# A change to a kernel

A Trainium2 kernel in raw Bass. Each change is traced through the code before it is run; then its result is given, and at the end why.

## The inputs

From the reference program:

~~~python
kernel_name = 'mk_decoder_preln_d1_seqx_r4_b667c4'
~~~

The reference program's inputs, by name, type and shape:

~~~text
x: float32 [4, 512, 256]
ctx_1024: float32 [4, 1601, 256]
L0_attn_Wz_f: float32 [256, 256]
L0_attn_bz_f: float32 [256]
L0_attn_Wh_f: float32 [256, 256]
L0_attn_bh_f: float32 [256]
L0_attn_Wz_b: float32 [256, 256]
L0_attn_bz_b: float32 [256]
L0_attn_Wh_b: float32 [256, 256]
L0_attn_bh_b: float32 [256]
L0_attn_W_out: float32 [512, 256]
L0_attn_b_out: float32 [256]
L0_xattn_Wq: float32 [256, 256]
L0_xattn_Wk: float32 [256, 256]
L0_xattn_Wv: float32 [256, 256]
L0_ffn_Wq: float32 [256, 512]
L0_ffn_bq: float32 [512]
L0_ffn_bn_gamma: float32 [64]
L0_ffn_bn_beta: float32 [64]
L0_ffn_sub_key0: float32 [32, 32]
L0_ffn_sub_key1: float32 [32, 32]
L0_ffn_expert_down: float32 [256, 256]
L0_ffn_expert_up: float32 [256, 256]
~~~

## The kernel

This version passes the check below. Parts that the changes do not touch are left out, as marked.

~~~python
import concourse.bass as bass
from concourse import mybir
from contextlib import ExitStack
F32 = mybir.dt.float32
F32R = mybir.dt.float32r
ALU = mybir.AluOpType
ACT = mybir.ActivationFunctionType
AX = mybir.AxisListType
P = 128
BATCH, SEQ, D = 4, 512, 256
TOKENS = BATCH * SEQ
TPB = SEQ // P
TILES = TOKENS // P
DC = D // P
CTX = 1601
CT = -(-CTX // P)
# ... lines 17 to 22 left out
HEADS, QD = 8, 64
HALF = QD // 2
KEYS, TOPK, EXPERTS = 32, 4, 256
QC = HEADS * QD // P
ATT_SCALE = float(D) ** -0.5
# ... lines 28 to 30 left out
    def sb(self, name, shape, dt=F32):
        return self.ctx.enter_context(self.nc.sbuf_tensor(f"{self.name}_{name}", shape, dt))
    def ps(self, name, shape, dt=F32):
        return self.ctx.enter_context(self.nc.psum_tensor(f"{self.name}_{name}", shape, dt))
    def sem(self, name):
        return self.ctx.enter_context(self.nc.semaphore(f"{self.name}_{name}"))
# ... lines 37 to 56 left out
        last = pe.matmul(out, ll, rh, start=False, stop=(i == n - 1))
    return last
def rstd_tail(dve, link, ve, root, y, t, u, rstd):
    link(dve.reciprocal(y, root))
    link(dve.tensor_tensor(t, y, y, ALU.mult))
    link(dve.scalar_tensor_tensor(out=u, in0=t, scalar=-0.5, in1=ve, op0=ALU.mult, op1=ALU.mult))
    return dve.scalar_tensor_tensor(out=rstd, in0=u, scalar=1.5, in1=y, op0=ALU.add, op1=ALU.mult)
def stage_gru(nc, keep, d):
    x_all, ident, mv2 = keep["x"], keep["ident"], keep["mv2"]
    Mh, Ml, WvTh, WvTl = keep["Mh"], keep["Ml"], keep["WvTh"], keep["WvTl"]
    q0h, q0l = keep["qT0"]
    with ExitStack() as ctx:
        st = Stage(nc, ctx, "gru")
        LEFT = keep["moments_left"]
        ZB = 3
# ... lines 72 to 83 left out
        ve, root, y0, t0, u0, rstd = (st.sb(n, [P, TILES]) for n in ("ve", "root", "y0", "t0", "u0", "rstd"))
# ... lines 85 to 89 left out
        hT = st.sb("hT", [P, 2, 2 * DC, SEQ])
        pT = st.ps("pT", [P, DC, SEQ])
        pP = st.ps("pP", [P, 4, SEQ])
        pO = st.ps("pO", [P, 2, 2, D])
# ... lines 94 to 100 left out
        ve_ready, root_ready, nbias_ready = st.sem("ve_ready"), st.sem("root_ready"), st.sem("nbias_ready")
# ... lines 102 to 104 left out
        proj_mm, gates, relu_ready, g_ready, zg_ready, h_ready = (
            st.sem(n) for n in ("proj_mm", "gates", "relu_ready", "g_ready", "zg_ready", "h_ready"))
        ve2_ready, x0_mm, x0_high, x0_low, q0_mm, q0_high = (
            st.sem(n) for n in ("ve2_ready", "x0_mm", "x0_high", "x0_low", "q0_mm", "q0_high"))
        xb_ready, out_mm, x2_ready = st.sem("xb_ready"), st.sem("out_mm"), st.sem("x2_ready")
# ... lines 110 to 112 left out
        FIRST = 6
        UNITS = 2 * DC
# ... lines 115 to 117 left out
        with nc.Block() as block:
# ... lines 119 to 163 left out
            def _(act):
# ... lines 165 to 189 left out
                for b in range(BATCH):
                    for u in range(UNITS):
                        n, way, ch = b * UNITS + u, u // DC, u % DC
                        for i in pieces_at(n):
                            act.wait_ge(ld_piece[i % RAW], 16 * (i // RAW + 1))
                            _, raw, hi, _ = pieces[i]
# ... lines 196 to 225 left out
            def _(dve):
                chained = [0]
                def link(ins):
                    chained[0] += 1
                    ins.then_inc(dve_chain, 1)
                    dve.wait_ge(dve_chain, chained[0])
# ... lines 232 to 282 left out
                def scan(b, u):
# ... lines 284 to 288 left out
                    keepg, add = c[:, n % ZB], z[:, n % ZB]
                    if u >= DC:
                        keepg, add = c[:, n % ZB, ::-1], z[:, n % ZB, ::-1]
# ... lines 292 to 356 left out
            def _(pe):
# ... lines 358 to 373 left out
                def output(b, t):
                    if t == 0:
                        pe.wait_ge(h_ready, UNITS * (b + 1))
                        if b >= 1:
                            pe.wait_ge(x2_ready, b)
                    for k in range(2 * DC):
                        last = pe.matmul(pO[:, t // 2, t % 2], hT[:, b % 2, k, t * P:(t + 1) * P], wout[:, k],
                                         start=(k == 0), stop=(k == 2 * DC - 1))
                    last.then_inc(out_mm, 1)
                def last_output(b):
                    def add(k, t):
# ... lines 385 to 441 left out
def stage_attention(nc, keep, d):
    x_all, ident, mv2, mv3 = keep["x"], keep["ident"], keep["mv2"], keep["mv3"]
# ... lines 444 to 446 left out
    KB = -(-CPAD // SEQ)
    RING = 3
    GROUPS = [range(i, min(i + 4, CT)) for i in range(0, CT, 4)]
# ... lines 450 to 479 left out
    with ExitStack() as ctx:
        st = Stage(nc, ctx, "att")
        ve, root, y0, t0, u0, rstd = (st.sb(n, [P, TILES]) for n in ("ve", "root", "y0", "t0", "u0", "rstd"))
# ... lines 483 to 495 left out
        pS = st.ps("pS", [P, KB * SEQ])
        pA = st.ps("pA", [P, SEQ])
        pR = st.ps("pR", [P, RING, SEQ])
        dve_chain, root_ready, ve_ready, xn_ready = (st.sem(n) for n in ("dve_chain", "root_ready", "ve_ready", "xn_ready"))
# ... lines 500 to 502 left out
        score_mm, max_ready, exp_ready, rinv_ready = (st.sem(n) for n in ("score_mm", "max_ready", "exp_ready", "rinv_ready"))
# ... lines 504 to 520 left out
        def half(it, which, n):
# ... lines 522 to 543 left out
        with nc.Block() as block:
            @block.sync
            def _(sp):
# ... lines 547 to 551 left out
            def _(pool):
                for m in (cTh[1], cTl[1]):
                    pool.memset(m[:, :, CTX:CPAD].bitcast(F32), 0.0).then_inc(pad_set, 1)
                for g in range(TILES):
                    for i in pieces_at(g):
                        pool.wait_ge(piece_hi, i + 1)
                        wait_context(pool, i)
                        _, raw, hi, lo = pieces[i]
                        pool.tensor_tensor(lo, raw(i % RAW), hi.bitcast(F32), ALU.subtract).then_inc(piece_lo, 1)
            @block.scalar
            def _(act):
# ... lines 563 to 577 left out
                def piece_high(i):
                    act.wait_ge(ld_piece[i % RAW], 16 * (i // RAW + 1))
                    wait_context(act, i)
                    _, raw, hi, _ = pieces[i]
                    act.activation(hi, raw(i % RAW), ACT.Copy).then_inc(piece_hi, 1)
                for g in range(TILES + 2):
                    if 0 <= g - 2 < TILES:
                        values(g - 2)
                    left = list(pieces_at(g)) if g < TILES else []
                    for it in SLOTS[g]:
                        if it[0] == "E":
# ... lines 589 to 592 left out
                            act.activation(prob[:, g % 2], pS[:, 0:CTX], ACT.Exp, bias=nmax[:, g % 2:g % 2 + 1],
                                           scale=ATT_SCALE, accum_out=rowsum[:, g % 2:g % 2 + 1]).then_inc(exp_ready, 1)
# ... lines 595 to 604 left out
            def _(dve):
                chained = [0]
                def note(ins):
                    ins.then_inc(dve_chain, 1)
                    chained[0] += 1
                    return chained[0]
                def link(ins):
                    dve.wait_ge(dve_chain, note(ins))
# ... lines 613 to 630 left out
                def output(g):
                    n = place[("O", g, 0)]
                    dve.wait_ge(bank_full, n + 1)
                    dve.tensor_tensor(x_all[:, g], pR[:, n % RING, 0:D], x_all[:, g], ALU.add).then_inc(bank_free, 1)
# ... lines 635 to 638 left out
                def row_max(g):
                    h = g % 2
                    for j in range(KB):
                        for it in lows(g, j):
                            low(it)
                        dve.wait_ge(score_mm, KB * g + j + 1)
# ... lines 645 to 650 left out
                    dve.tensor_scalar(nmax[:, h:h + 1], tmax[:, h:h + 1], -ATT_SCALE, None, ALU.mult).then_inc(max_ready, 1)
                left = range(keep["moments_left"] * TPB, TILES)
# ... lines 653 to 658 left out
                dve.tensor_scalar(ve[:, TPB:], mv2[:, TPB:, 1], LN_EPS, None, ALU.add).then_inc(ve_ready, 1)
                for g in range(TILES + 2):
# ... lines 661 to 675 left out
                    if g == 0:
                        dve.wait_ge(root_ready, 1)
# ... lines 678 to 680 left out
                    if g == TPB + 1:
                        dve.wait_ge(x3_ready, TPB)
                        dve.tensor_scalar(ve[:, 0:TPB], mv3[:, 0:TPB, 1], LN_EPS, None, ALU.add).then_inc(ve_ready, 1)
                    if g == TILES - 1:
                        dve.wait_ge(root_ready, 2)
# ... lines 686 to 688 left out
            def _(pe):
                def scores(g):
                    b, t = g // TPB, g % TPB
                    if b >= 1:
                        pe.wait_ge(bank_free, place[("Q", b, DC - 1)] + 1)
                    if b >= 1 and t == 0:
                        pe.wait_ge(piece_lo, PIECES * b)
                        pe.wait_ge(pad_set, 2)
                    if g >= 1:
                        pe.wait_ge(exp_ready, g)
                    for j in range(KB):
                        for it in between_scores(g, j):
                            item(it)
                        a, e = j * SEQ, min((j + 1) * SEQ, CPAD)
                        split_products(pe, pS[:, a:e], [
                            (tuple(q[:, k, t * P:(t + 1) * P] for q in qT[b % 2]),
                             (cTh[b % 2][:, k, a:e], cTl[b % 2][:, k, a:e])) for k in range(DC)]).then_inc(score_mm, 1)
                def item(it):
# ... lines 707 to 728 left out
                    elif kind == "Q":
                        pe.wait_ge(bank_free, place[("X", a, DC - 1)] + 1)
# ... lines 731 to 748 left out
                for g in range(TILES + 2):
                    if g < TILES:
                        scores(g)
                    for it in SLOTS[g]:
                        if it[0] not in "ES" and it not in early(g):
                            item(it)
def stage_ffn(nc, keep, d):
    x_all, ident, mv3 = keep["x"], keep["ident"], keep["mv3"]
    wqh, wql = keep["wqh"], keep["wql"]
# ... lines 758 to 766 stand in the diff
    QS = BATCH * QC
    ES = BATCH * DC
    with ExitStack() as ctx:
        st = Stage(nc, ctx, "ffn")
        down = st.sb("down", [P, DC, D])
        dnh, dnl = (st.sb(n, [P, DC, D], F32R) for n in ("dnh", "dnl"))
        up = st.sb("up", [P, DC, D])
        bq = st.sb("bq", [P, QC])
# ... lines 775 to 811 stand in the diff
        pK = pN = st.ps("pK", [P, SEQ])
        pB = st.ps("pB", [P, SEQ])
        def query_bank(n):
            return pO[:, n % 4] if n % 4 < 2 else pS[:, n % 4 - 2]
        def expert_bank(m):
            return pO[:, m % 4] if m % 4 < 2 else pT[:, m % 4 - 2]
        ld_down, ld_small, ld_key, ld_up = st.sem("ld_down"), st.sem("ld_small"), st.sem("ld_key"), st.sem("ld_up")
        zeroed, pair_ready, const_ready, dve_chain = (st.sem(n) for n in ("zeroed", "pair_ready", "const_ready", "dve_chain"))
        ve_ready, root_ready, down_high, down_low = (st.sem(n) for n in ("ve_ready", "root_ready", "down_high", "down_low"))
        keyn_ready, key_mm, key_ready = st.sem("keyn_ready"), st.sem("key_mm"), st.sem("key_ready")
        xn_ready, xT_mm, xTh_ready, xTl_ready = (st.sem(n) for n in ("xn_ready", "xT_mm", "xTh_ready", "xTl_ready"))
# ... lines 823 to 844 stand in the diff
            elif n < FIRST_ACT:
                eng.wait_ge(q_ready_pool, QC * (n - FIRST_POOL) + chunks)
            else:
                eng.wait_ge(q_ready_act, QC * (n - FIRST_ACT) + chunks)
# ... lines 849 to 857 stand in the diff
                sp.dma_start(bq[:], d["fbq"]).then_inc(ld_small, 16)
                sp.dma_start(affine[:], d["bn"]).then_inc(ld_small, 16)
                sp.dma_start(down[:], d["downT"].rearrange("(k p) n -> p k n", p=P)).then_inc(ld_down, 16)
# ... lines 861 to 868 stand in the diff
                    sp.wait_ge(y_ready, i + 1)
                    sp.dma_start(o[i], x_all[:, i]).then_inc(stored, 16)
                sp.wait_ge(stored, 16 * TILES)
# ... lines 872 to 902 stand in the diff
                    if i < LASTS:
                        outer(pool, i, 0, HEADS // 2).then_inc(prod_ready, 1)
                        pool.wait_ge(prod_ready, i + 1)
                        last = prod[:, i % PB, 0, EXPERTS - 1:EXPERTS]
# ... lines 907 to 919 stand in the diff
                        last = act.activation(xTs[b][0][:, k], pT[:, k], ACT.Copy)
                    last.then_inc(xTh_ready, 1)
                act.wait_ge(ld_small, 32)
                for b in range(BATCH):
                    for j in range(QC):
                        n = b * QC + j
                        act.wait_ge(query_mm, n + 1)
                        act.activation(qT[:, j, b * SEQ:(b + 1) * SEQ], query_bank(n), ACT.Identity,
                                       bias=bq[:, j:j + 1]).then_inc(query_read, 1)
# ... lines 929 to 940 stand in the diff
                        act.activation(q, q, ACT.Identity, scale=bn[:, 0:1], bias=bn[:, 1:2])\
                            .then_inc(q_ready_act, 1)
                def squared(n):
                    if n >= 1:
                        act.wait_ge(norm_mm, n)
                    for c in range(QC):
# ... lines 947 to 994 stand in the diff
                chained = [0]
                def note(ins):
                    ins.then_inc(dve_chain, 1)
                    chained[0] += 1
                    return chained[0]
                def need(count):
                    dve.wait_ge(dve_chain, count)
                def link(ins):
                    need(note(ins))
# ... lines 1004 to 1011 left out
                def low(b):
                    dve.wait_ge(xTh_ready, b)
                    for k in range(DC):
                        last = dve.tensor_tensor(xTs[b][1][:, k], pT[:, k], xTs[b][0][:, k].bitcast(F32), ALU.subtract)
# ... lines 1016 to 1022 stand in the diff
                link(dve.tensor_reduce(ku[:], keysq[:], AX.X, ALU.add))
                dve.tensor_scalar(k2[:], ku[:], NORM_EPS ** 2, None, ALU.max).then_inc(ve_ready, 1)
                for b in range(BATCH):
                    for j in range(QC):
                        n = b * QC + j
                        dve.wait_ge(query_read, n + 1)
                        last = dve.bn_stats(stats[:, n], qT[:, j, b * SEQ:(b + 1) * SEQ])
                        if j == 1 and b + 1 < BATCH:
                            low(b + 1)
# ... lines 1032 to 1040 stand in the diff
                    if b == 1:
                        dve.wait_ge(key_mm, 1)
                        dve.tensor_copy(keyT[:], pK[:, 0:P]).then_inc(key_ready, 1)
                link(last)
                dve.bn_aggr(mv[:], stats[:]).then_inc(mv_ready, 1)
                dve.wait_ge(avg_mm, 1)
                dve.tensor_scalar(avg[:, 1:2], pB[:, 1:2], BN_EPS, None, ALU.add)
# ... lines 1048 to 1056 stand in the diff
                def normed(n):
                    for c in range(QC):
                        q = qT[:, c, n * COLS:(n + 1) * COLS]
# ... lines 1060 to 1147 stand in the diff
                    dve.wait_ge(weight_mm, i - PB + 1)
                    a = note(outer(dve, i, 0, 1))
# ... lines 1150 to 1204 stand in the diff
                    pe.wait_ge(xn_ready, b)
                    if b >= 2:
# ... lines 1207 to 1212 left out
                def expert_product(m):
                    b, c = m // DC, m % DC
                    if m < 2:
                        pe.wait_ge(query_read, QS - 3 + m)
                    elif m < 4:
                        pe.wait_ge(xTl_ready, BATCH - 1)
                    else:
                        pe.wait_ge(gelu_ready, m - 3)
                    split_products(pe, expert_bank(m), [
                        ((dnh[:, k, c * P:(c + 1) * P], dnl[:, k, c * P:(c + 1) * P]), (xTs[b][0][:, k], xTs[b][1][:, k]))
                        for k in range(DC)]).then_inc(expert_mm, 1)
                def norms(n):
                    pe.wait_ge(sq_ready, n + 1)
                    if n >= 1:
                        pe.wait_ge(n2_ready, n)
                    for t in range(PER):
                        for c in range(QC):
                            a = t * HALVES + 4 * c
                            last = pe.matmul(pN[:, a:a + 4], sq[:, c, t * P:(t + 1) * P], group_of[:], start=True, stop=True)
                    last.then_inc(norm_mm, 1)
                def scores(i):
                    wait_query(pe, i // PER, QC)
                    if i >= 2:
                        pe.wait_ge(s_ready, i - 1)
                    for c in range(QC):
                        last = pe.matmul(pS[:, i % 2, c * P:(c + 1) * P], qT[:, c, i * P:(i + 1) * P], keyT[:],
                                         start=True, stop=True)
                    last.then_inc(score_mm, 1)
# ... lines 1241 to 1262 stand in the diff
                        pe.wait_ge(xTl_ready, b)
                    for j in range(QC):
# ... lines 1265 to 1272 left out
                    if b == 1:
                        pe.wait_ge(keyn_ready, 1)
                        pe.transpose(pK[:, 0:P], keyn[:], ident[:]).then_inc(key_mm, 1)
# ... lines 1276 to 1280 left out
                for m in range(1, 3):
                    expert_product(m)
# ... lines 1283 to 1316 stand in the diff
        keep = {"x": st.sb("x", [P, TILES, D]), "ident": st.sb("ident", [P, P]), "mv2": st.sb("mv2", [P, TILES, 2]),
                "mv3": st.sb("mv3", [P, TILES, 2]), "moments_left": BATCH - 2}
        for n in ("Mh", "Ml", "WvTh", "WvTl"):
            keep[n] = st.sb(n, [P, DC, D], F32R)
# ... lines 1321 to 1363 left out
~~~

## The check

Each version is built for the chip and then run in the instruction-level simulator with its race detector on. The run must end, and the outputs must be finite and agree with the reference within bounds. A version can fail by a data race, a semaphore race, a deadlock, NaN or inf, wrong values, a read of memory that it has not written, or a refusal by the build. The simulator fills memory that was never written with NaN and refuses most reads of bytes that still belong to an earlier tile.

## Change 1, to the kernel above

~~~diff
--- before.py
+++ after.py
@@ -758,9 +758,11 @@
     PER = 2
     GROUPS = TILES // PER
     HALVES = 2 * HEADS
-    ROW = KEYS + TOPK
-    ABOVE = 8.0
+    PAD = TOPK
+    ROW = KEYS + PAD
+    ABOVE = 3.0e38
     FIRSTS = EXPERTS // KEYS
+    NEAR = KEYS + FIRSTS
     COLS = PER * P
     WEIGH, SUM = 5, 3
     PB = 3
@@ -775,37 +777,35 @@
         affine = st.sb("affine", [P, 2])
         key = st.sb("key", [P, P])
         keysq, keyn, keyT = st.sb("keysq", [P, P]), st.sb("keyn", [P, P]), st.sb("keyT", [P, P])
-        k2, kroot, ky, kt, ku, kinv = (st.sb(n, [P, 1]) for n in ("k2", "kroot", "ky", "kt", "ku", "kinv"))
+        k2, ku, kinv = (st.sb(n, [P, 1]) for n in ("k2", "ku", "kinv"))
         pair = st.sb("pair", [P, P])
         group_of = st.sb("group_of", [P, 4])
-        ve, root, y0, t0, u0, rstd = (st.sb(n, [P, TILES]) for n in ("ve", "root", "y0", "t0", "u0", "rstd"))
+        mhalf = st.sb("mhalf", [P, 1])
+        ve, rstd = (st.sb(n, [P, TILES]) for n in ("ve", "rstd"))
         xn = st.sb("xn", [P, 2, TPB, D])
         xTs = [keep["xT0"]] + [[st.sb(f"xT{b}{n}", [P, DC, SEQ], F32R) for n in "hl"] for b in range(1, BATCH)]
         qT = st.sb("qT", [P, QC, TOKENS])
         gT = st.sb("gT", [P, DC, TOKENS])
         stats = st.sb("stats", [P, QS, 6])
         mv, avg = st.sb("mv", [P, 2]), st.sb("avg", [P, 2])
-        nmean, diff, bve, broot, by, bt, bu, brstd = (
-            st.sb(n, [P, 1]) for n in ("nmean", "diff", "bve", "broot", "by", "bt", "bu", "brstd"))
+        nmean, diff, bve, brstd = (st.sb(n, [P, 1]) for n in ("nmean", "diff", "bve", "brstd"))
         bn = st.sb("bn", [P, 2])
         sq = st.sb("sq", [P, QC, COLS])
-        n2, nroot, ny, nt, nu, ninv = (st.sb(n, [P, 2, PER * HALVES]) for n in ("n2", "nroot", "ny", "nt", "nu", "ninv"))
-        s = st.sb("s", [P, 2, PER, HALVES, ROW])
-        picked = st.sb("picked", [P, PER, HALVES, ROW])
+        n2, ninv = (st.sb(n, [P, 2, PER * HALVES]) for n in ("n2", "ninv"))
+        s = st.sb("s", [P, 2, PER, HEADS, 2 * ROW])
+        picked = st.sb("picked", [P, PER, HEADS, 2 * ROW])
         top = st.sb("top", [P, 2, PER, HALVES, 2 * TOPK])
-        e = st.sb("e", [P, 2, PER, HALVES, KEYS])
-        etop = st.sb("etop", [P, 2, PER, HALVES, TOPK])
-        total = st.sb("total", [P, PER, HEADS, 2])
-        inv = st.sb("inv", [P, PER, HEADS, 2])
-        both = st.sb("both", [P, PER * HEADS])
-        raw1 = st.sb("raw1", [P, PER * HEADS, FIRSTS])
-        sum1, rest, restn = (st.sb(n, [P, PER, HEADS]) for n in ("sum1", "rest", "restn"))
+        ttop = st.sb("ttop", [P, 2, PER * HALVES, TOPK])
+        e = st.sb("e", [P, 2, PER, HEADS, NEAR])
+        total = st.sb("total", [P, PER * HEADS, 2])
+        inv = st.sb("inv", [P, PER * HEADS, 2])
+        near = st.sb("near", [P, 2, PER * HEADS, NEAR])
+        share = st.sb("share", [P, PER * HEADS, FIRSTS])
+        own = st.sb("own", [P, PER])
         first = st.sb("first", [P, 2, PER, HEADS, FIRSTS])
-        second = st.sb("second", [P, 2, PER, HEADS, KEYS])
         clamped = st.sb("clamped", [P, 2, PER])
         prod = st.sb("prod", [P, PB, HEADS, EXPERTS])
         hT = st.sb("hT", [P, 2, DC, P])
-        y = st.sb("y", [P, 2, D])
         pT = pW = st.ps("pT", [P, DC, SEQ])
         pO = st.ps("pO", [P, 2, SEQ])
         pS = st.ps("pS", [P, 2, SEQ])
@@ -823,22 +823,19 @@
         query_mm, query_read, expert_mm, gelu_ready = (
             st.sem(n) for n in ("query_mm", "query_read", "expert_mm", "gelu_ready"))
         mv_ready, avg_mm, bn_ready = st.sem("mv_ready"), st.sem("avg_mm"), st.sem("bn_ready")
-        sq_ready, norm_mm, n2_ready, nroot_ready = (
-            st.sem(n) for n in ("sq_ready", "norm_mm", "n2_ready", "nroot_ready"))
+        sq_ready, norm_mm, n2_ready, ninv_ready = (
+            st.sem(n) for n in ("sq_ready", "norm_mm", "n2_ready", "ninv_ready"))
         q_ready_dve, q_ready_pool, q_ready_act = (st.sem(n) for n in ("q_ready_dve", "q_ready_pool", "q_ready_act"))
-        score_mm, s_ready, top_ready, e_ready, etop_ready = (
-            st.sem(n) for n in ("score_mm", "s_ready", "top_ready", "e_ready", "etop_ready"))
-        weights_ready, prod_ready, prod_done, part_ready, weight_mm, h_ready, out_mm = (
-            st.sem(n) for n in ("weights_ready", "prod_ready", "prod_done", "part_ready", "weight_mm", "h_ready", "out_mm"))
-        out_read, y_ready, stored = st.sem("out_read"), st.sem("y_ready"), st.sem("stored")
-        ADD = WEIGH + 2
-        POOL_ADDS = TILES - WEIGH
+        score_mm, s_ready, scaled, top_ready, e_ready, ttop_ready, etop_ready, picked_ready = (
+            st.sem(n) for n in ("score_mm", "s_ready", "scaled", "top_ready", "e_ready", "ttop_ready", "etop_ready",
+                                "picked_ready"))
+        weights_ready, prod_ready, prod_done, weight_mm, h_ready, out_mm = (
+            st.sem(n) for n in ("weights_ready", "prod_ready", "prod_done", "weight_mm", "h_ready", "out_mm"))
+        part_pool, part_dve = st.sem("part_pool"), st.sem("part_dve")
+        y_ready, stored = st.sem("y_ready"), st.sem("stored")
         FIRST_POOL, FIRST_ACT = 2, 4
-        LEFT = TILES - WEIGH + 1
         LASTS = TILES - PER
         SHARE = 5
-        FOLDED = (4, 2)
-        FOLD_AT = (12, 13)
         def wait_query(eng, n, chunks):
             if n < FIRST_POOL:
                 eng.wait_ge(q_ready_dve, QC * n + chunks)
@@ -849,9 +846,10 @@
         def outer(eng, i, a, b):
             n, t = i // PER, i % PER
             shape = [P, b - a, FIRSTS, KEYS]
+            second = near[:, n % 2, t * HEADS + a:t * HEADS + b, 0:KEYS]
             return eng.tensor_tensor(prod[:, i % PB, a:b].rearrange("p h (i j) -> p h i j", j=KEYS),
                                      first[:, n % 2, t, a:b].unsqueeze(3).broadcast_to(shape),
-                                     second[:, n % 2, t, a:b].unsqueeze(2).broadcast_to(shape), ALU.mult)
+                                     second.unsqueeze(2).broadcast_to(shape), ALU.mult)
         with nc.Block() as block:
             @block.sync
             def _(sp):
@@ -861,8 +859,8 @@
                 sp.wait_ge(zeroed, 1)
                 for h in range(2):
                     for half in range(2):
-                        q = (2 * h + half) * HALF
-                        sp.dma_start(key[q:q + HALF, q:q + HALF], d["keys"][half]).then_inc(ld_key, 16)
+                        r, q = (2 * h + 1 - half) * HALF, (2 * h + half) * HALF
+                        sp.dma_start(key[r:r + HALF, q:q + HALF], d["keys"][half]).then_inc(ld_key, 16)
                 sp.dma_start(up[:], d["up"].rearrange("(c p) n -> p c n", p=P)).then_inc(ld_up, 16)
                 o = d["out"].rearrange("b (t p) d -> (b t) p d", p=P)
                 for i in range(TILES):
@@ -872,31 +870,51 @@
             @block.gpsimd
             def _(pool):
                 pool.memset(key[:], 0.0).then_inc(zeroed, 1)
+                pool.memset(mhalf[:], -0.5).then_inc(const_ready, 1)
+                def inverse_root(out, value):
+                    return pool.tensor_tensor(out, value, mhalf[:].broadcast_to([P, out.shape[1]]), ALU.pow)
+                pool.wait_ge(const_ready, 1)
+                pool.wait_ge(ve_ready, 1)
+                inverse_root(rstd[:, TPB:], ve[:, TPB:]).then_inc(root_ready, 1)
                 pool.memset(pair[:], 0.0).then_inc(pair_ready, 1)
                 pool.memset(group_of[:], 0.0).then_inc(const_ready, 1)
                 for n, off in enumerate((0, QD, -QD)):
                     pool.wait_ge(pair_ready, n + 1)
                     pool.affine_select(out=pair[:], in_=pair[:], compare_op=ALU.not_equal, fill=0.5, base=off,
                                        pattern=[[-1, P]], channel_multiplier=1).then_inc(pair_ready, 1)
-                pool.wait_ge(const_ready, 1)
+                pool.wait_ge(ve_ready, 2)
+                inverse_root(kinv[:], k2[:]).then_inc(root_ready, 1)
+                pool.wait_ge(root_ready, 2)
+                pool.wait_ge(const_ready, 2)
                 pool.wait_ge(pair_ready, 4)
                 for q in range(4):
-                    pool.memset(group_of[q * HALF:(q + 1) * HALF, q:q + 1], 1.0).then_inc(const_ready, 1)
-                pool.wait_ge(const_ready, 5)
-                pool.memset(s[:, :, :, :, KEYS:ROW], ABOVE).then_inc(const_ready, 1)
+                    pool.memset(group_of[q * HALF:(q + 1) * HALF, q ^ 1:(q ^ 1) + 1], 1.0).then_inc(const_ready, 1)
+                pool.wait_ge(const_ready, 6)
+                pool.memset(s[:, :, :, :, 0:PAD], ABOVE).then_inc(const_ready, 1)
+                pool.memset(s[:, :, :, :, 2 * ROW - PAD:], ABOVE).then_inc(const_ready, 1)
+                pool.wait_ge(ve_ready, 3)
+                inverse_root(brstd[:], bve[:]).then_inc(root_ready, 1)
                 pool.wait_ge(bn_ready, 1)
                 for n in range(FIRST_POOL, FIRST_ACT):
                     for c in range(QC):
                         q = qT[:, c, n * COLS:(n + 1) * COLS]
                         pool.tensor_scalar(q, q, bn[:, 0:1], bn[:, 1:2], ALU.mult, ALU.add).then_inc(q_ready_pool, 1)
-                def add_output(i):
-                    pool.wait_ge(out_read, i + 1)
-                    pool.tensor_tensor(x_all[:, i], y[:, i % 2], x_all[:, i], ALU.add).then_inc(y_ready, 1)
-                for i in range(TILES):
+                def inverse_norms(n):
+                    pool.wait_ge(n2_ready, n + 1)
+                    inverse_root(ninv[:, n % 2], n2[:, n % 2]).then_inc(ninv_ready, 1)
+                def scale(i):
                     n, t = i // PER, i % PER
-                    if t == 0:
-                        for j in range(max(i - ADD, 0), i - ADD + PER):
-                            add_output(j)
+                    pool.wait_ge(s_ready, i + 1)
+                    pool.wait_ge(ninv_ready, n + 1)
+                    if n >= 2:
+                        pool.wait_ge(weights_ready, n - 1)
+                    by = ninv[:, n % 2, t * HALVES:(t + 1) * HALVES].rearrange("p (h s) -> p h s", s=2)
+                    pool.tensor_tensor(e[:, n % 2, t, :, 0:KEYS], s[:, n % 2, t, :, PAD:ROW],
+                                       by[:, :, 0:1].broadcast_to([P, HEADS, KEYS]), ALU.mult)
+                    pool.tensor_tensor(e[:, n % 2, t, :, KEYS:NEAR], s[:, n % 2, t, :, ROW:ROW + FIRSTS],
+                                       by[:, :, 1:2].broadcast_to([P, HEADS, FIRSTS]), ALU.mult).then_inc(scaled, 1)
+                def products(i):
+                    n, t = i // PER, i % PER
                     pool.wait_ge(weights_ready, n + 1)
                     if i >= PB:
                         pool.wait_ge(weight_mm, i - PB + 1)
@@ -907,13 +925,20 @@
                         pool.tensor_tensor(last, last, clamped[:, n % 2, t:t + 1], ALU.add).then_inc(prod_done, 1)
                         outer(pool, i, HEADS // 2, HEADS).then_inc(prod_done, 1)
                     else:
-                        outer(pool, i, SHARE, HEADS).then_inc(part_ready, 1)
-                for i in range(TILES - ADD, POOL_ADDS):
-                    add_output(i)
+                        outer(pool, i, SHARE, HEADS).then_inc(part_pool, 1)
+                inverse_norms(0)
+                scale(0)
+                scale(1)
+                inverse_norms(1)
+                for n in range(GROUPS):
+                    for t in range(PER):
+                        if n + 1 < GROUPS:
+                            scale(PER * (n + 1) + t)
+                        products(PER * n + t)
+                    if n + 2 < GROUPS:
+                        inverse_norms(n + 2)
             @block.scalar
             def _(act):
-                act.wait_ge(ve_ready, 1)
-                act.activation(root[:, TPB:], ve[:, TPB:], ACT.Sqrt).then_inc(root_ready, 1)
                 def high(b):
                     act.wait_ge(xT_mm, b)
                     for k in range(DC):
@@ -929,12 +954,8 @@
                         if j == 1 and b + 1 < BATCH:
                             high(b + 1)
                     if b == 0:
-                        act.wait_ge(ve_ready, 2)
-                        act.activation(kroot[:], k2[:], ACT.Sqrt).then_inc(root_ready, 1)
                         act.wait_ge(ld_down, 16)
                         act.activation(dnh[:], down[:], ACT.Copy).then_inc(down_high, 1)
-                act.wait_ge(ve_ready, 3)
-                act.activation(broot[:], bve[:], ACT.Sqrt).then_inc(root_ready, 1)
                 def normed(n):
                     for c in range(QC):
                         q = qT[:, c, n * COLS:(n + 1) * COLS]
@@ -947,48 +968,51 @@
                         wait_query(act, n, c + 1)
                         last = act.activation(sq[:, c], qT[:, c, n * COLS:(n + 1) * COLS], ACT.Square)
                     last.then_inc(sq_ready, 1)
-                def norm_root(n):
-                    act.wait_ge(n2_ready, n + 1)
-                    act.activation(nroot[:, n % 2], n2[:, n % 2], ACT.Sqrt).then_inc(nroot_ready, 1)
+                def gelu(m):
+                    b, c = m // DC, m % DC
+                    act.wait_ge(expert_mm, m + 1)
+                    act.activation(gT[:, c, b * SEQ:(b + 1) * SEQ], expert_bank(m), ACT.Gelu).then_inc(gelu_ready, 1)
+                def take_scores(i):
+                    act.wait_ge(score_mm, i + 1)
+                    if i >= 2 * PER:
+                        act.wait_ge(picked_ready, i - 2 * PER + 1)
+                        act.wait_ge(scaled, i - 2 * PER + 1)
+                    act.activation(s[:, (i // PER) % 2, i % PER, :, PAD:2 * ROW - PAD],
+                                   pS[:, i % 2].rearrange("p (h k) -> p h k", k=2 * KEYS), ACT.Copy).then_inc(s_ready, 1)
                 def exponentials(i):
                     n, t = i // PER, i % PER
-                    act.wait_ge(s_ready, i + 1)
-                    if n >= 2:
-                        act.wait_ge(weights_ready, n - 1)
-                    act.activation(e[:, n % 2, t], s[:, n % 2, t, :, 0:KEYS], ACT.Exp).then_inc(e_ready, 1)
+                    act.wait_ge(scaled, i + 1)
+                    act.activation(e[:, n % 2, t], e[:, n % 2, t], ACT.Exp).then_inc(e_ready, 1)
+                def top_exponentials(n):
+                    act.wait_ge(ttop_ready, n + 1)
+                    act.activation(ttop[:, n % 2], ttop[:, n % 2], ACT.Exp).then_inc(etop_ready, 1)
                 def read_output(i):
                     act.wait_ge(out_mm, i + 1)
-                    if i >= 2:
-                        act.wait_ge(y_ready, i - 1)
-                    act.activation(y[:, i % 2], pO[:, i % 2, 0:D], ACT.Copy).then_inc(out_read, 1)
-                for n in range(2):
-                    squared(n)
-                    norm_root(n)
+                    act.activation(x_all[:, i], pO[:, i % 2, 0:D], ACT.Copy).then_inc(y_ready, 1)
+                for m in range(3):
+                    gelu(m)
+                take_scores(0)
+                take_scores(1)
+                squared(0)
+                squared(1)
+                for m in range(3, ES):
+                    gelu(m)
                 squared(2)
                 for n in range(GROUPS):
-                    if n >= 1 and n + 1 < GROUPS:
-                        if n + 1 >= FIRST_ACT:
-                            normed(n + 1)
-                        if n + 1 > 2:
-                            squared(n + 1)
                     for t in range(PER):
                         i = PER * n + t
+                        if 2 <= i + 1 < TILES:
+                            take_scores(i + 1)
                         exponentials(i)
-                        if t == 0 and i - WEIGH - 1 >= 0:
+                        if t == PER - 1:
+                            top_exponentials(n)
+                        if t == 0 and 3 <= n + 2 < GROUPS:
+                            if n + 2 >= FIRST_ACT:
+                                normed(n + 2)
+                            squared(n + 2)
+                        if i - WEIGH - 1 >= 0:
                             read_output(i - WEIGH - 1)
-                    act.wait_ge(top_ready, 2 * PER * (n + 1))
-                    act.activation(etop[:, n % 2], top[:, n % 2, :, :, TOPK:], ACT.Exp).then_inc(etop_ready, 1)
-                    if n >= 1 and n + 1 < GROUPS:
-                        norm_root(n + 1)
-                    if PER * n - WEIGH >= 0:
-                        read_output(PER * n - WEIGH)
-                    if n == 0:
-                        for m in range(ES):
-                            b, c = m // DC, m % DC
-                            act.wait_ge(expert_mm, m + 1)
-                            act.activation(gT[:, c, b * SEQ:(b + 1) * SEQ], expert_bank(m), ACT.Gelu)\
-                                .then_inc(gelu_ready, 1)
-                for i in range(TILES - WEIGH - 1, POOL_ADDS):
+                for i in range(TILES - WEIGH - 1, TILES):
                     read_output(i)
             @block.vector
             def _(dve):
@@ -1016,7 +1040,6 @@
                     last.then_inc(xTl_ready, 1)
                 dve.tensor_scalar(ve[:, TPB:], mv3[:, TPB:, 1], LN_EPS, None, ALU.add).then_inc(ve_ready, 1)
                 dve.wait_ge(root_ready, 1)
-                link(rstd_tail(dve, link, ve[:, TPB:], root[:, TPB:], y0[:, TPB:], t0[:, TPB:], u0[:, TPB:], rstd[:, TPB:]))
                 normalise(1)
                 dve.wait_ge(ld_key, 64)
                 link(dve.tensor_tensor(keysq[:], key[:], key[:], ALU.mult))
@@ -1032,9 +1055,7 @@
                             if b + 2 < BATCH:
                                 normalise(b + 2)
                     if b == 0:
-                        dve.wait_ge(ve_ready, 2)
                         dve.wait_ge(root_ready, 2)
-                        link(rstd_tail(dve, link, k2[:], kroot[:], ky[:], kt[:], ku[:], kinv[:]))
                         dve.tensor_scalar(keyn[:], key[:], kinv[:], None, ALU.mult).then_inc(keyn_ready, 1)
                         dve.wait_ge(down_high, 1)
                         dve.tensor_tensor(dnl[:], down[:], dnh[:].bitcast(F32), ALU.subtract).then_inc(down_low, 1)
@@ -1048,9 +1069,7 @@
                 dve.tensor_scalar(nmean[:], pB[:, 0:1], -1.0, None, ALU.mult)
                 link(dve.tensor_tensor(diff[:], mv[:, 0:1], pB[:, 0:1], ALU.subtract))
                 dve.tensor_scalar(bve[:], diff[:], diff[:], avg[:, 1:2], ALU.mult, ALU.add).then_inc(ve_ready, 1)
-                dve.wait_ge(ve_ready, 3)
                 dve.wait_ge(root_ready, 3)
-                link(rstd_tail(dve, link, bve[:], broot[:], by[:], bt[:], bu[:], brstd[:]))
                 link(dve.tensor_tensor(bn[:, 0:1], affine[:, 0:1], brstd[:], ALU.mult))
                 dve.tensor_scalar(bn[:, 1:2], bn[:, 0:1], nmean[:], affine[:, 1:2], ALU.mult, ALU.add).then_inc(bn_ready, 1)
                 dve.wait_ge(bn_ready, 1)
@@ -1060,88 +1079,64 @@
                         dve.tensor_scalar(q, q, bn[:, 0:1], bn[:, 1:2], ALU.mult, ALU.add).then_inc(q_ready_dve, 1)
                 def squares(n):
                     dve.wait_ge(norm_mm, n + 1)
+                    if n >= 2:
+                        dve.wait_ge(ninv_ready, n - 1)
                     dve.tensor_scalar(n2[:, n % 2], pN[:, 0:PER * HALVES], NORM_EPS ** 2, None, ALU.max)\
                         .then_inc(n2_ready, 1)
-                def inverse_norm_steps(n):
-                    h = n % 2
-                    yy, t, u = ny[:, h], nt[:, h], nu[:, h]
-                    dve.wait_ge(nroot_ready, n + 1)
-                    a = note(dve.reciprocal(yy, nroot[:, h]))
-                    yield
-                    need(a)
-                    a = note(dve.tensor_tensor(t, yy, yy, ALU.mult))
-                    yield
-                    need(a)
-                    a = note(dve.scalar_tensor_tensor(out=u, in0=t, scalar=-0.5, in1=n2[:, h], op0=ALU.mult,
-                                                      op1=ALU.mult))
-                    yield
-                    need(a)
-                    norms_at.append(note(dve.scalar_tensor_tensor(out=ninv[:, h], in0=u, scalar=1.5, in1=yy,
-                                                                  op0=ALU.add, op1=ALU.mult)))
-                    yield
                 def top_scores(i):
                     n, t = i // PER, i % PER
                     h = n % 2
-                    dve.wait_ge(score_mm, i + 1)
-                    need(norms_at[n])
-                    if n >= 2:
-                        dve.wait_ge(e_ready, PER * (n - 1))
-                    scale = ninv[:, h, t * HALVES:(t + 1) * HALVES].unsqueeze(2).broadcast_to([P, HALVES, KEYS])
-                    dve.tensor_tensor(s[:, h, t, :, 0:KEYS], pS[:, i % 2].rearrange("p (g k) -> p g k", k=KEYS),
-                                      scale, ALU.mult).then_inc(s_ready, 1)
-                    if t > 0 and i >= WEIGH:
-                        weigh(i - WEIGH)
                     dve.wait_ge(s_ready, i + 1)
-                    if n >= 2:
-                        dve.wait_ge(etop_ready, n - 1)
                     for g in range(HALVES):
-                        ins = dve.max(top[:, h, t, g], s[:, h, t, g])
+                        a = (g % 2) * ROW
+                        ins = dve.max(top[:, h, t, g], s[:, h, t, g // 2, a:a + ROW])
                         if g % HEADS == HEADS - 1:
                             ins.then_inc(top_ready, 1)
+                    if i >= WEIGH:
+                        weigh(i - WEIGH)
                     if i == 0:
+                        squares(0)
+                    if i == 1:
                         squares(1)
+                    dve.wait_ge(top_ready, 2 * i + 2)
+                    if t == PER - 1:
+                        dve.wait_ge(ninv_ready, n + 1)
+                        dve.tensor_tensor(ttop[:, h], top[:, h, :, :, TOPK:].rearrange("p t g k -> p (t g) k"),
+                                          ninv[:, h].unsqueeze(2).broadcast_to([P, PER * HALVES, TOPK]),
+                                          ALU.mult).then_inc(ttop_ready, 1)
                     for g in range(HALVES):
-                        if g % HEADS == 0:
-                            dve.wait_ge(top_ready, 2 * i + g // HEADS + 1)
-                        last = dve.match_replace(picked[:, t, g], top[:, h, t, g], s[:, h, t, g], ABOVE)
-                    picked_at.append(note(last))
-                def weights(n, norm_step):
+                        a = (g % 2) * ROW
+                        last = dve.match_replace(picked[:, t, g // 2, a:a + ROW], top[:, h, t, g],
+                                                 s[:, h, t, g // 2, a:a + ROW], ABOVE)
+                    last.then_inc(picked_ready, 1)
+                def weights(n):
                     h = n % 2
-                    mark = picked[:].rearrange("p t (h s) k -> p (t h) s k", s=2)
-                    ex = e[:, h].rearrange("p t (h s) k -> p (t h) s k", s=2)
+                    mark = picked[:].rearrange("p t h k -> p (t h) k")[:, :, PAD:PAD + NEAR]
+                    ex = e[:, h].rearrange("p t h k -> p (t h) k")
                     dve.wait_ge(etop_ready, n + 1)
-                    sums = note(dve.tensor_reduce(total[:].rearrange("p t h s -> p (t h s)"),
-                                                  etop[:, h].rearrange("p t g k -> p (t g) k"), AX.X, ALU.add))
+                    sums = note(dve.tensor_reduce(total[:].rearrange("p h s -> p (h s)"), ttop[:, h], AX.X, ALU.add))
                     dve.wait_ge(e_ready, PER * (n + 1))
-                    need(picked_at[PER * n + PER - 1])
-                    own = note(dve.scalar_tensor_tensor(out=raw1[:], in0=mark[:, :, 0, 0:FIRSTS], scalar=ABOVE / 2,
-                                                        in1=ex[:, :, 0, 0:FIRSTS], op0=ALU.is_gt, op1=ALU.mult))
+                    dve.wait_ge(picked_ready, PER * (n + 1))
+                    if n >= 2:
+                        dve.wait_ge(prod_done, 2 * PER * (n - 1))
+                    masked = note(dve.scalar_tensor_tensor(out=near[:, h], in0=mark, scalar=ABOVE / 2, in1=ex,
+                                                           op0=ALU.is_gt, op1=ALU.mult))
                     need(sums)
                     inverse = note(dve.reciprocal(inv[:], total[:]))
-                    if n >= 2:
-                        dve.wait_ge(prod_done, 2 * PER * (n - 1))
-                    dve.scalar_tensor_tensor(out=second[:, h].rearrange("p t h k -> p (t h) k"),
-                                             in0=mark[:, :, 1, 0:KEYS], scalar=ABOVE / 2, in1=ex[:, :, 1],
-                                             op0=ALU.is_gt, op1=ALU.mult)
-                    need(own)
-                    owned = note(dve.tensor_reduce(sum1[:].rearrange("p t h -> p (t h)"), raw1[:], AX.X, ALU.add))
                     need(inverse)
-                    product = note(dve.tensor_tensor(both[:].rearrange("p (t h) -> p t h", t=PER), inv[:, :, :, 0],
-                                                     inv[:, :, :, 1], ALU.mult))
-                    next(norm_step)
+                    need(masked)
+                    part = [P, PER * HEADS, FIRSTS]
+                    shares = note(dve.tensor_tensor(share[:], near[:, h, :, KEYS:NEAR], inv[:, :, 1:2].broadcast_to(part),
+                                                    ALU.mult))
+                    need(shares)
+                    owned = note(dve.tensor_reduce(own[:], share[:].rearrange("p (t h) i -> p t (h i)", t=PER), AX.X,
+                                                   ALU.add))
+                    ins = dve.tensor_tensor(first[:, h].rearrange("p t h i -> p (t h) i"), share[:],
+                                            inv[:, :, 0:1].broadcast_to(part), ALU.mult)
+                    note(ins)
                     need(owned)
-                    left = note(dve.tensor_tensor(rest[:], total[:, :, :, 0], sum1[:], ALU.subtract))
-                    next(norm_step)
-                    need(left)
-                    left = note(dve.tensor_tensor(restn[:], rest[:], inv[:, :, :, 0], ALU.mult))
-                    next(norm_step)
-                    need(left)
-                    dve.tensor_reduce(clamped[:, h], restn[:], AX.X, ALU.add)
-                    need(product)
-                    dve.tensor_tensor(first[:, h].rearrange("p t h i -> p (t h) i"), raw1[:],
-                                      both[:].unsqueeze(2).broadcast_to([P, PER * HEADS, FIRSTS]),
-                                      ALU.mult).then_inc(weights_ready, 1)
-                    next(norm_step)
+                    dve.tensor_scalar(clamped[:, h], own[:], -1.0, float(HEADS), ALU.mult, ALU.add)\
+                        .then_inc(weights_ready, 1)
                 def shared_products(i):
                     n, t = i // PER, i % PER
                     dve.wait_ge(weights_ready, n + 1)
@@ -1150,55 +1145,30 @@
                     outer(dve, i, 1, SHARE)
                     last = prod[:, i % PB, 0, EXPERTS - 1:EXPERTS]
                     need(a)
-                    parts_at.append(note(dve.tensor_tensor(last, last, clamped[:, n % 2, t:t + 1], ALU.add)))
-                def fold(i):
-                    dve.wait_ge(part_ready, i - LASTS + 1)
-                    need(parts_at[i - LASTS])
-                    n = HEADS
-                    while n > FOLDED[i - LASTS]:
-                        n //= 2
-                        last = dve.tensor_tensor(prod[:, i % PB, 0:n], prod[:, i % PB, 0:n], prod[:, i % PB, n:2 * n],
-                                                 ALU.add)
-                        if n > FOLDED[i - LASTS]:
-                            link(last)
-                    last.then_inc(prod_done, 2)
+                    dve.tensor_tensor(last, last, clamped[:, n % 2, t:t + 1], ALU.add).then_inc(part_dve, 1)
                 def weigh(i):
                     dve.wait_ge(weight_mm, i + 1)
                     if i >= 2:
                         dve.wait_ge(out_mm, i - 1)
                     dve.tensor_tensor(hT[:, i % 2], pW[:, i % 2, 0:DC * P].rearrange("p (c n) -> p c n", n=P),
                                       gT[:, :, i * P:(i + 1) * P], ALU.mult).then_inc(h_ready, 1)
-                def output(i):
-                    dve.wait_ge(out_mm, i + 1)
-                    dve.wait_ge(y_ready, i)
-                    dve.tensor_tensor(x_all[:, i], pO[:, i % 2, 0:D], x_all[:, i], ALU.add).then_inc(y_ready, 1)
-                norms_at, picked_at, parts_at = [], [], []
                 normed(0)
                 normed(1)
-                squares(0)
-                for _ in inverse_norm_steps(0):
-                    pass
-                dve.wait_ge(const_ready, 6)
+                dve.wait_ge(const_ready, 8)
                 for i in range(TILES):
                     n, t = i // PER, i % PER
-                    if t == 0 and i >= WEIGH:
-                        weigh(i - WEIGH)
                     top_scores(i)
                     if t == PER - 1:
-                        if 1 <= n and n + 1 < GROUPS:
-                            squares(n + 1)
+                        if n + 2 < GROUPS:
+                            squares(n + 2)
                         if i == TILES - 1:
                             weigh(i - WEIGH + 1)
-                        weights(n, inverse_norm_steps(n + 1) if n + 1 < GROUPS else iter(range(PER * 2)))
+                        weights(n)
                 shared_products(LASTS)
+                weigh(LASTS - 2)
                 shared_products(LASTS + 1)
-                for i in range(LEFT, TILES):
-                    if i in FOLD_AT:
-                        fold(LASTS + FOLD_AT.index(i))
+                for i in range(LASTS - 1, TILES):
                     weigh(i)
-                    if i - 1 >= POOL_ADDS:
-                        output(i - 1)
-                output(TILES - 1)
             @block.tensor
             def _(pe):
                 def transposes(b):
@@ -1241,22 +1211,23 @@
                 def sum_heads(i):
                     if i >= 2:
                         pe.wait_ge(h_ready, i - 1)
-                    pe.wait_ge(prod_done, 2 * (i + 1))
-                    heads = HEADS if i < LASTS else FOLDED[i - LASTS]
+                    if i < LASTS:
+                        pe.wait_ge(prod_done, 2 * (i + 1))
+                    else:
+                        pe.wait_ge(part_pool, i - LASTS + 1)
+                        pe.wait_ge(part_dve, i - LASTS + 1)
                     for c in range(DC):
-                        for h in range(heads):
+                        for h in range(HEADS):
                             last = pe.matmul(pW[:, i % 2, c * P:(c + 1) * P], prod[:, i % PB, h, c * P:(c + 1) * P],
-                                             ident[:], start=(h == 0), stop=(h == heads - 1))
+                                             ident[:], start=(h == 0), stop=(h == HEADS - 1), is_transpose=True)
                     last.then_inc(weight_mm, 1)
                 def mix(i):
+                    if i >= 2:
+                        pe.wait_ge(y_ready, i - 1)
+                    pe.matmul(pO[:, i % 2, 0:D], ident[:], x_all[:, i], start=True, stop=False)
                     pe.wait_ge(h_ready, i + 1)
-                    if i >= 2:
-                        if i - 2 < POOL_ADDS:
-                            pe.wait_ge(out_read, i - 1)
-                        else:
-                            pe.wait_ge(y_ready, i - 1)
                     for c in range(DC):
-                        last = pe.matmul(pO[:, i % 2, 0:D], hT[:, i % 2, c], up[:, c], start=(c == 0), stop=(c == DC - 1))
+                        last = pe.matmul(pO[:, i % 2, 0:D], hT[:, i % 2, c], up[:, c], start=False, stop=(c == DC - 1))
                     last.then_inc(out_mm, 1)
                 for b in range(BATCH):
                     if b >= 1:
@@ -1283,34 +1254,32 @@
                 pe.wait_ge(const_ready, 6)
                 pe.wait_ge(key_ready, 1)
                 pe.wait_ge(query_read, QS)
+                scores(0)
+                scores(1)
                 norms(0)
-                scores(0)
                 norms(1)
-                scores(1)
-                expert_product(3)
+                for m in range(3, ES):
+                    expert_product(m)
                 scores(2)
                 norms(2)
                 scores(3)
-                for m in range(4, ES):
-                    expert_product(m)
                 pe.wait_ge(gelu_ready, ES)
                 pe.wait_ge(ld_up, 16)
-                for i in range(TILES):
+                for i in range(2, TILES):
                     n, t = i // PER, i % PER
-                    if t == PER - 1 and 2 <= n and n + 1 < GROUPS:
-                        norms(n + 1)
-                    if 3 <= i and i + 1 < TILES:
-                        scores(i + 1)
+                    if i + 2 < TILES:
+                        scores(i + 2)
                     if 0 <= i - WEIGH - 1:
                         mix(i - WEIGH - 1)
                     if 0 <= i - SUM:
                         sum_heads(i - SUM)
-                mix(TILES - WEIGH - 1)
+                    if t == 0 and n + 2 < GROUPS:
+                        norms(n + 2)
                 for i in range(TILES - SUM, TILES):
-                    mix(i - 2)
+                    mix(i - 3)
                     sum_heads(i)
-                mix(TILES - 2)
-                mix(TILES - 1)
+                for i in range(TILES - 3, TILES):
+                    mix(i)
 def program(nc, d):
     with ExitStack() as ctx:
         st = Stage(nc, ctx, "keep")
~~~

### Trace

1. Hunks in order.
 - Constants: `PAD = 4`, `ROW = 36`, `ABOVE = 3.0e38`, `NEAR = 40`.
 - Buffers: `s`, `picked` become `[.., HEADS, 72]`; `e` is 40 wide; `near`, `share`, `own`, `ttop`, `mhalf` are new; `second`, `y` and the root temporaries go.
 - Semaphores: `ninv_ready`, `scaled`, `ttop_ready`, `picked_ready`, `part_pool`, `part_dve` are new; `nroot_ready`, `part_ready`, `out_read` go.
 - sync: key blocks land off the diagonal.
 - gpsimd: `pow` for inverse roots, `group_of` column `q ^ 1`, score scaling, no output add.
 - scalar: PSUM scores to `s`, in-place exponentials, output copied into `x_all`.
 - vector: max on unscaled scores, new `weights`, no fold.
 - tensor: `is_transpose=True` head sum, residual through `ident`, new issue order.

2. Layout of `s`. Pads are 0:4 and 68:72; `take_scores` writes 4:68. For even g, `a = 0` reads 0:36, pad plus 32 keys; for odd g, 36:72 is 32 keys plus pad. Eight maxima are four pads and the top four. `match_replace` marks the picked keys with 3e38, and `ABOVE / 2` separates them. DVE waits `const_ready` 8: mhalf 1, group_of 2, four blocks 6, two pads 8. PE's 6 therefore still covers `group_of`.

3. Does the slot swap hold together? `r = (2 * h + 1 - half) * HALF`, `q = (2 * h + half) * HALF`: features of half 0 give scores in the odd slot. `group_of[..., q ^ 1]` puts the norm of feature block q in column q^1, the same slot. `mark` is 4:44: 32 second-half keys, then 8 first-half keys at 36:44. `e` uses the same order, with `by` slots 0 and 1. `share` takes `near[KEYS:NEAR]` times `inv[..1]`, and `first` multiplies by `inv[..0]`. The old clamped sum of (total−sum1)/total over eight heads equals `HEADS` minus the shares. The algebra is unchanged, since the norm is positive and leaves the ranking alone.

4. Inverse roots. `mhalf` is awaited through `const_ready` 1. `rstd` follows `ve_ready` 1, `kinv` 2, `brstd` 3, giving `root_ready` 1, 2, 3 in DVE's waiting order. The removed `ve_ready` waits on DVE are implied, because Pool waited for them before raising `root_ready`. All operands are SBUF, so the GPSIMD PSUM ban is respected. The Trainium skill does not say whether `pow` is available to a Pool `tensor_tensor`; nothing printed forbids it.

5. Slot reuse of `s`: tile 4 reuses tile 0's slot. ACT waits `picked_ready` 1 and `scaled` 1, so both readers are finished. Tile 15 waits for 12 of each, which covers tile 11. `pS` bank reuse: `scores(i)` waits `s_ready` i-1, raised by ACT's read of tile i-2.

6. `e`, `near`, `ttop`, `ninv`. `scale` for group 2 waits `weights_ready` 1, after DVE has read group 0's `e`. Its two Pool writes carry one increment on the second; the Trainium skill states each Q7 core is strict FIFO, and both writes use each core's own partitions. `near` at n=2 waits `prod_done` 4, products 0 and 1; at n=7 it waits 24, products through 11. `ttop(n)` is rewritten after `weights(n-2)` awaited its exponential. `inverse_norms(n + 2)` follows products that awaited `weights_ready` n+1, hence after DVE's use of `ninv`.

7. Is `first` complete when `weights_ready` rises? It is issued before `clamped`, whose increment signals. VectorE is strict FIFO and the pipe drains between ops, so completion of the later op covers the earlier write for another engine. `share`, `own`, `inv` and `near` each have a `need` before their same-engine read.

8. Start-up for a deadlock. ACT does gelu 0..2, takes scores 0 and 1, then squares 0. PE issues scores 0 and 1 first, needing only DVE's `normed`, then norms(0). DVE max(0) leads to `squares(0)`, so norms(1) has `n2_ready` 1. Expert 7 needs `gelu_ready` 4; gelu(3) follows squared(1), already free. norms(2) needs `sq_ready` 3, after all gelus, and `n2_ready` 2 from DVE i=1. DVE's `squares(2)` before `weights(0)` gets `norm_mm` 3. Expert product 0 is in left-out lines. No cycle.

9. Middle trip, PE i=6: scores(8) needs `s_ready` 7 (ACT i=5) and `normed(4)` (ACT i=4). mix(0) needs `h_ready` 1 from DVE i=5. sum_heads(3) needs `prod_done` 8 and `h_ready` 2 from DVE i=6. norms(5) needs ACT's squared(5), issued before `read_output(0)`. Each provider lies earlier.

10. Tail. DVE i=15 weighs 10 and 11; 11 needs sum_heads(11) at PE i=14 and `out_mm` 10 from mix(9) at i=15. mix(9) needs `y_ready` 8, ACT i=13. sum_heads(14) needs both part semaphores and `h_ready` 13, which is `weigh(LASTS - 2)`. That weigh needs `weight_mm` 13 and `out_mm` 11, issued earlier by PE. `shared_products(15)` also needs 13. weigh(15) needs `out_mm` 14, mix(13), which needs `h_ready` 14 and `y_ready` 12. The chain ends.

11. Output path. mix puts `ident.T @ x` first with start, then accumulates into the same bank. For i≥2, `y_ready` i-1 covers ACT's read of that bank; for 0 and 1, `gelu_ready` ES does. ACT overwrites `x_all[:, i]` only after `out_mm`, so PE has read it. The store waits `y_ready` i+1, now raised only by ACT in order.

12. Does a transpose-mode head sum accumulate? `prod`, `ident` and `pW` are fp32, and data is the first operand, `in.T @ identity`. The Trainium skill's PSUM page says a transpose of 1- or 2-byte elements never accumulates, whereas an fp32 transpose sets the written bits. That limits the ban to narrow types; an fp32 one adds when start is off and the written bits are set. Had it overwritten, only head 7 would remain. The `c = 1` start clears bits only after `c = 0` has finished. This stays the main uncertainty.

13. Space: `second` (4 KiB), `y` (2 KiB), `raw1` and the old `e` (8 KiB) outweigh `near` (5 KiB), the new `e` (5 KiB) and `ttop` (1 KiB). No growth that matters.

14. No fault follows from the printed lines. The riskiest access is the accumulating fp32 transpose into `pW`, closed by `start=(h == 0)` with fp32 on both sides. The next is the `s` slot reuse, closed by `act.wait_ge(picked_ready, i - 2 * PER + 1)`. The forecast is a pass, with wrong values as the likeliest alternative.

Verdict before the run: it passes the check (chance of passing: 77 in 100).

### Result

The version passed the check. It also gave the right result on a Trainium2 chip.

## Why change 1 passed

A near version failed with a semaphore race:

~~~text
SemaphoreRace: PE (I-6348) waits for semaphore $213 ffn_prod_done >= 28, which can be met by Pool (I-4528) (incremented it to 27), Pool (I-4529) (incremented it to 28) and also by Pool (I-4528) (incremented it to 27), DVE (I-5660) (incremented it to 31): on hardware the wait may pass after either.
~~~

From that version to this one:

~~~diff
--- before.py
+++ after.py
@@ -832,4 +832,5 @@
         weights_ready, prod_ready, prod_done, weight_mm, h_ready, out_mm = (
             st.sem(n) for n in ("weights_ready", "prod_ready", "prod_done", "weight_mm", "h_ready", "out_mm"))
+        part_pool, part_dve = st.sem("part_pool"), st.sem("part_dve")
         y_ready, stored = st.sem("y_ready"), st.sem("stored")
         FIRST_POOL, FIRST_ACT = 2, 4
@@ -925,5 +926,5 @@
                         outer(pool, i, HEADS // 2, HEADS).then_inc(prod_done, 1)
                     else:
-                        outer(pool, i, SHARE, HEADS).then_inc(prod_done, 1)
+                        outer(pool, i, SHARE, HEADS).then_inc(part_pool, 1)
                 inverse_norms(0)
                 scale(0)
@@ -1145,5 +1146,5 @@
                     last = prod[:, i % PB, 0, EXPERTS - 1:EXPERTS]
                     need(a)
-                    dve.tensor_tensor(last, last, clamped[:, n % 2, t:t + 1], ALU.add).then_inc(prod_done, 1)
+                    dve.tensor_tensor(last, last, clamped[:, n % 2, t:t + 1], ALU.add).then_inc(part_dve, 1)
                 def weigh(i):
                     dve.wait_ge(weight_mm, i + 1)
@@ -1211,5 +1212,9 @@
                     if i >= 2:
                         pe.wait_ge(h_ready, i - 1)
-                    pe.wait_ge(prod_done, 2 * (i + 1))
+                    if i < LASTS:
+                        pe.wait_ge(prod_done, 2 * (i + 1))
+                    else:
+                        pe.wait_ge(part_pool, i - LASTS + 1)
+                        pe.wait_ge(part_dve, i - LASTS + 1)
                     for c in range(DC):
                         for h in range(HEADS):
~~~

The easiest place to break was the last two tiles, where Pool and DVE split one product. `LASTS` is 14, and in both versions Pool adds two to `prod_done` for each of tiles 0 to 13, ending at 28. In the near version both engines' shared-tile increments also went to `prod_done`.

DVE's `shared_products(14)` waits for `weights_ready` 8 and `weight_mm` 12. The second proves only tile 11 summed, so nothing orders DVE after Pool's tile 13. `sum_heads(13)` waits for 2 * 14 = 28. The message names that wait: Pool I-4528 to 27 and I-4529 to 28 can meet it, but so can I-4528 plus DVE I-5660. A DVE increment could stand in for tile 13's second half.

Now DVE's add has `.then_inc(part_dve, 1)` and Pool's share has `.then_inc(part_pool, 1)`. So only Pool raises `prod_done`, and `sum_heads` waits for each part semaphore separately from tile 14 on. The rule, that different increments must not be able to meet one wait, comes from the check and the message.

The kernel before the change also had DVE raise `prod_done`, in `fold`. There `dve.wait_ge(part_ready, i - LASTS + 1)` put it behind Pool's shared product, which Pool issues after tile 13. The near version's effect on a chip was not run.

The trace in hindsight. The forecast was right. Step 10 met the deciding line ("sum_heads(14) needs both part semaphores") but only as a deadlock check; no step asked which engines raise `prod_done`.

Step 7 gives a false ground in "the pipe drains between ops": the Trainium skill says that drain is not a data-visibility fence, and an instruction that is not held starts earlier. Its conclusion, that the increment on `clamped` also covers `first`, was accepted by the check. Step 8 is false in "needing only DVE's `normed`": PE first waits for `const_ready` 6, `key_ready` 1 and `query_read` 16.

The result settles Pool `pow` (step 4) and the accumulating fp32 transpose (step 12) for this kernel. Step 8 left expert product 0 to lines left out.

To carry over. When work on a tile is split between two engines, list every engine that increments each semaphore and check that no wait on an earlier count can be met by the other engine's increment; separate semaphores, or a wait that orders one engine behind the other, close it.
